# Two attention layers with an expert mixture and a spiking feed-forward

A Trainium2 kernel in raw Bass, and a series of changes to it. Each change is traced through the code, then its result is given.

The kernel runs two layers over eight groups of two batches. Layer 0 is attention with rotation and routed experts. In layer 1 each group passes through a front (moments, projections), a 40-slot attention pass and a tail (output projection, feed-forward, spiking steps) that spreads over the following turns. Every engine has its own instruction stream; in layer 1 PE, ACT, DVE and Pool build theirs from generators that name slots, and `in_turn` sorts the tail steps by slot. PE fills PSUM banks, ACT and DVE split results into float16 high and low parts, Pool does powers and spike counts, and SP moves data by DMA. Order between engines comes only from semaphores: `Signal` counts events, and `Banks` counts fills and reads of PSUM banks.

## The kernel

This version passes the check below. Parts that the changes do not touch are left out, as marked.

~~~python
from contextlib import ExitStack
import numpy as np
import concourse.bass as bass
from concourse import mybir
F32 = mybir.dt.float32
F16 = mybir.dt.float16
ALU = mybir.AluOpType
ACT = mybir.ActivationFunctionType
AX_X = mybir.AxisListType.X
P = 128
NB, SEQ, D = 16, 256, 256
DT = D // P
PAIR = 2
T = PAIR * SEQ
TT = T // P
GROUPS = NB // PAIR
EXPERTS, SHARED = 32, 4
CHUNKS = EXPERTS + SHARED
FC = 8
TOP_GROUPS, TOP_K = 4, 6
EXPERT_GROUPS = 8
ROUTED_SCALE = 2.5
HEADS, HD = 16, 16
STEPS, BETA, THRESHOLD = 5, 0.9, 1.0
EPS = 1e-5
SX = 16.0
SW = 256.0
SR = 8.0
SV = 16.0
SM = 16.0
SF = 1.0 / 16.0
BIG = 1.0e30
WEIGHTS = {}
# ... lines 34 to 39 left out
STAGES = 3
# ... lines 41 to 44 left out
ROUNDS = (7, 2)
STAGE = tuple(-(-c // (r * STAGES)) for c, r in zip(_cols, ROUNDS))
WCOLS = tuple(n * r * STAGES for n, r in zip(STAGE, ROUNDS))
CONSTS = {}
CCOLS = 0
# ... lines 50 to 53 left out
HEAD = 4
# ... lines 55 to 58 left out
    def at(self, g, event):
        return HEAD + g * len(self.events) + self.events.index(event) + 1
def wait(eng, sem, value):
    if not isinstance(value, int) or value > 0:
        eng.wait_ge(sem, value)
class Banks:
    def __init__(self, banks, full, read, steps):
        self.banks, self.full, self.read, self.steps = banks, full, read, list(steps)
    def bank(self, step):
        return self.banks[self.steps.index(step) % len(self.banks)]
    def reader(self, step):
        return self.read[self.steps.index(step) % len(self.banks)]
# ... lines 71 to 75 left out
    def wait_free(self, eng, g, step):
        wait(eng, self.reader(step), self.read_at(g, step, 0))
    def wait_full(self, eng, g, step):
        eng.wait_ge(self.full, self.full_at(g, step))
    def wait_read(self, eng, g, step):
        eng.wait_ge(self.reader(step), self.read_at(g, step))
# ... lines 82 to 108 left out
def build(nc, x, ctx, gates, weights0, weights1, consts, ebias, bqk, bv, bo, x_mid, den_mid, out):
    with ExitStack() as whole:
        sem = lambda name: whole.enter_context(nc.semaphore(name))
        psum = [whole.enter_context(nc.psum_tensor(f"bank{b}", [P, 512], F32)) for b in range(8)]
        def sb(name, shape, dt=F32, to=whole):
            return to.enter_context(nc.sbuf_tensor(name, shape, dt))
# ... lines 115 to 146 left out
            def _(sp):
                for t, src in ((table[:, :], consts), (bias_qk[:, :], bqk),
                               (bias_e[:, :], ebias.partition_broadcast(P)),
                               (bias_v[:, :], bv.partition_broadcast(P)),
                               (bias_o[:, :], bo.partition_broadcast(P)),
                               (gate_in[:, :], gates.partition_broadcast(P))):
                    sp.dma_start(t, src).then_inc(consts_in, 16)
                for s in range(STAGES):
                    sp.dma_start(stage[:, s, 0:STAGE[0]], weights0[:, s * STAGE[0]:(s + 1) * STAGE[0]]) \
                      .then_inc(loaded[s], 16)
                for k, src, before, rounds in packs:
                    n = STAGE[k]
                    with sp.Fori(1 if k == 0 else 0, rounds) as i:
                        for s in range(STAGES):
                            sp.wait_ge(split, (i + before) * STAGES + s - STAGES + 1)
                            sp.dma_start(stage[:, s, 0:n], src[:, bass.ds(i * (STAGES * n) + s * n, n)]) \
                              .then_inc(loaded[s], 16)
            @block.scalar
            def _(act):
                act.wait_ge(consts_in, 6 * 16)
                nc.scalar.activation(tanh_g[:, :], gate_in[:, :], ACT.Tanh).then_inc(tanh_done, 1)
                for k, _, before, rounds in packs:
                    n = STAGE[k]
                    with act.Fori(0, rounds) as i:
                        for s in range(STAGES):
                            act.wait_ge(loaded[s], (i + before) * 16 + 16)
                            nc.scalar.activation(w_hi[k][:, bass.ds(i * (STAGES * n) + s * n, n)], stage[:, s, 0:n],
                                                 ACT.Copy, scale=SW).then_inc(rounded, 1)
            @block.vector
            def _(dve):
                nc.vector.memset(minus_half[:, :], -0.5).then_inc(setup_done, 1)
                dve.wait_ge(consts_in, 6 * 16)
                nc.vector.tensor_copy(pick16[:, :], const("pick")).then_inc(setup_done, 1)
                dve.wait_ge(tanh_done, 1)
                for k, undo in enumerate((1 / SV, 1 / SW, 1.0, 1 / STEPS)):
                    nc.vector.tensor_scalar(step_of[:, k:k + 1], tanh_g[:, k:k + 1], undo, None, ALU.mult) \
                      .then_inc(setup_done, 1)
                for k, _, before, rounds in packs:
                    n = STAGE[k]
                    with dve.Fori(0, rounds) as i:
                        for s in range(STAGES):
                            dve.wait_ge(rounded, (i + before) * STAGES + s + 1)
                            cols = bass.ds(i * (STAGES * n) + s * n, n)
                            nc.vector.scalar_tensor_tensor(out=w_lo[k][:, cols], in0=stage[:, s, 0:n], scalar=SW,
                                                           in1=w_hi[k][:, cols], op0=ALU.mult, op1=ALU.subtract) \
                              .then_inc(split, 1)
# ... lines 193 to 213 left out
        with ExitStack() as first:
# ... lines 215 to 254 left out
            FILL = {"ctx0": 0, "ctx1": 0, "k0": 2, "k1": 3, "v0": 4, "v1": 5, "x0": 7, "x1": 7, "q0": 9, "q1": 10,
# ... lines 256 to 282 left out
            def attend_sp(sp, i, j):
# ... lines 284 to 287 left out
                if not isinstance(g, int) or g > 0:
                    ring.wait_full(sp, g - 1, "ctx1")
                sp.dma_start(ctx_tok[:, :, :], ctx[2 * i + j]).then_inc(ctx_in, 16)
            def attend_pe(pe, i, j):
# ... lines 292 to 374 left out
                def high(step, hi, scale):
                    yield FILL[step]
                    ring.wait_full(act, g, step)
                    nc.scalar.activation(hi, ring.bank(step)[:, :], ACT.Copy, scale=scale).then_inc(hi_done.sem, 1)
# ... lines 379 to 405 left out
            def moments_of(dve, sig, src):
# ... lines 407 to 412 left out
                nc.vector.tensor_scalar(var_eps[:, :], moments[:, :, 1], EPS, None, ALU.add).then_inc(sig.sem, 1)
            def normalise(dve, sig, k, rs, g, src):
                dve.wait_ge(rs.sem, rs.at(g, f"{k}"))
                for tt in range(TT):
                    ins = nc.vector.tensor_scalar(xn[:, tt, :], src[:, tt, :], moments[:, tt, 0:1], rstd[:, tt:tt + 1],
                                                  ALU.subtract, ALU.mult)
                ins.then_inc(sig.sem, 1)
            def low_of_bank(dve, rg, sig, g, step, key, hi, lo, scale, cols=slice(None), rows=slice(None)):
                dve.wait_ge(sig.sem, sig.at(g, key))
                nc.vector.scalar_tensor_tensor(out=lo, in0=rg.bank(step)[rows, cols], scalar=scale, in1=hi,
                                               op0=ALU.mult, op1=ALU.subtract).then_inc(rg.reader(step), 1)
            def attend_dve(dve, i, j):
                p, g = j, 2 * i + j
                def low(step, hi, lo, scale):
                    yield FILL[step]
                    low_of_bank(dve, ring, hi_done, g, step, step, hi, lo, scale)
                def turn(s):
                    cos = const(f"c{s}").unsqueeze(1).to_broadcast([P, PAIR, SEQ])
                    sin = const(f"s{s}").unsqueeze(1).to_broadcast([P, PAIR, SEQ])
                    for m, (fa, fb) in enumerate(((cos, sin), (sin, cos))):
                        yield FILL[f"{s}{m}"]
                        ring.wait_full(dve, g, f"{s}{m}")
                        src = ring.bank(f"{s}{m}")[:, :].rearrange("p (b t) -> p b t", b=PAIR)
                        for n, f in enumerate((fa, fb)):
                            ins = nc.vector.tensor_tensor(
                                rot[s][:, 2 * m + n, :].rearrange("p (b t) -> p b t", b=PAIR), src, f, ALU.mult)
                        ins.then_inc(ring.reader(f"{s}{m}"), 1)
                def values(n):
                    yield from low(f"v{n}", v_hi[:, 2 * n:2 * n + 2, :].rearrange("p t d -> p (t d)"),
# ... lines 442 to 495 left out
            def router(dve, g):
                V = nc.vector
                def done(ins):
                    dve.drain()
                yield
# ... lines 501 to 545 left out
            def attend_pool(pool, i, j):
                g = 2 * i + j
                def power(k):
                    pool.wait_ge(norm.sem, norm.at(g, f"var{k}"))
                    nc.gpsimd.tensor_tensor(rstd[:, :], var_eps[:, :], minus_half[:, :], ALU.pow) \
                      .then_inc(rsqrt.sem, 1)
                def turn(s):
                    for m in range(2):
                        ring.wait_read(pool, g, f"{s}{m}")
                    nc.gpsimd.tensor_tensor(rot[s][:, 0, :], rot[s][:, 0, :], rot[s][:, 2, :], ALU.subtract)
                    nc.gpsimd.tensor_tensor(rot[s][:, 1, :], rot[s][:, 1, :], rot[s][:, 3, :], ALU.add) \
                      .then_inc(turned.sem, 1)
# ... lines 558 to 660 left out
            def _(sp):
                attend_sp(sp, 0, 0)
                attend_sp(sp, 0, 1)
                with sp.Fori(0, GROUPS // 2 - 1) as i:
                    for j in range(2):
                        experts_sp(sp, i, j)
                        attend_sp(sp, i + 1, j)
                for j in range(2):
                    experts_sp(sp, GROUPS // 2 - 1, j)
                for j in range(2):
                    sp.wait_ge(x_out[j], 16 * (GROUPS // 2))
            @block.tensor
            def _(pe):
                pe.wait_ge(preset, 1)
                both(pe, attend_pe, experts_pe)
            @block.scalar
            def _(act):
                both(act, attend_act, experts_act)
            @block.vector
            def _(dve):
                for p in range(2):
                    nc.vector.memset(comb_t[p][64:96, :], 0.0)
                nc.vector.memset(g_pad[:, :, EXPERT_GROUPS:], BIG)
                nc.vector.memset(e_pad[:, :, EXPERTS:], BIG).then_inc(preset, 1)
                dve.wait_ge(preset, 1)
                both(dve, attend_dve, experts_dve)
            @block.gpsimd
            def _(pool):
                for s in (norm, rsqrt, hi_done, lo_done, turned, combined, up_done, relu_done, cb_done, gated_done,
                          hid_done, hid_hi_done, hid_lo_done, down_done, x_done):
                    pool.sem_inc(s.sem, HEAD)
                for s in ring.read:
                    pool.sem_inc(s, HEAD)
                both(pool, attend_pool, experts_pool)
        layer0.close()
        with ExitStack() as second:
# ... lines 697 to 709 left out
            q_stack, k_stack = ([sb(f"{n}_stack{b}", [P, HEADS, SEQ], F16, second) for b in range(PAIR)] for n in "qk")
            row_max = sb("row_max", [P, 2, HEADS], to=second)
            max_hi, max_lo = (sb(f"max_{n}", [HEADS, SEQ], F16, second) for n in ("hi", "lo"))
            NPR = 4
            prob = sb("prob", [P, NPR, 2, SEQ], to=second)
# ... lines 715 to 725 left out
            drive, leak, spike, spikes = (sb(n, [P, TT * D], to=second) for n in ("drive", "leak", "spike", "spikes"))
            mem = [sb(f"mem{k}", [P, TT * D], to=second) for k in range(2)]
            acc, ubank = psum[0:2], psum[2]
            heads = range(HEADS)
            ROW = HEADS + 4
            SLOTS = PAIR * ROW
            MAX = tuple(b * ROW for b in range(PAIR))
            TURN = tuple(b * ROW + HEADS for b in range(PAIR))
            MIX_LAG = 2
            firsts = Banks(psum[3:4], sem("b_first_full"), [sem("b_first_read")],
                           [s for b in range(PAIR) for s in (*(f"{b}max{h}" for h in heads), f"{b}turn")])
            seconds = Banks(psum[4:6], sem("b_second_full"), [sem(f"b_second_read{b}") for b in range(2)],
                            [f"{b}exp{h}" for b in range(PAIR) for h in heads])
            FRONT = {"ctx0": 3, "ctx1": 4, "k0": 6, "k1": 8, "x0": 11, "x1": 12, "q0": 14, "q1": 16,
                     "v0": 18, "v1": 20}
            front = Banks(psum[6:7], sem("b_front_full"), [sem("b_front_read")], list(FRONT))
            MIXED = tuple((b + 2) * ROW for b in range(PAIR))
            WO = (MIXED[1] + 1, MIXED[1] + 6)
            NORM, F_AT, UP_AT, UP_STEP, DOWN_LAG = WO[1] + 1, WO[1] + 5, WO[1] + 7, 4, 5
            DRIVE_AT = UP_AT + UP_STEP * (FC - 1) + DOWN_LAG + 1
            FIRE_STEP = 4
            def fire_slot(k, c):
                return DRIVE_AT + 1 + FIRE_STEP * (2 * (k - 2) + c) // 2
            FIRED_AT = DRIVE_AT + 1 + FIRE_STEP * STEPS
            tail = Banks(psum[7:8], sem("b_tail_full"), [sem("b_tail_read")],
                         ["wo0", "wo1", "f0", "f1"] + [f"up{f}" for f in range(FC)])
            TAIL_TURNS = FIRED_AT // SLOTS
            x_in, ctx_in, res_in, x_out = (sem(f"b_{n}") for n in ("x_in", "ctx_in", "res_in", "x_out"))
            norm = Signal(sem("b_norm"), ["var0", "xn0"])
            norm_f = Signal(sem("b_norm_f"), ["var0", "xn0"])
            rsqrt, rsqrt_f = Signal(sem("b_rsqrt"), ["0"]), Signal(sem("b_rsqrt_f"), ["0"])
            front_hi = Signal(sem("b_front_hi"), ["ctx0", "ctx1", "k0", "k1", "x0", "x1", "q0", "q1"])
            front_lo = Signal(sem("b_front_lo"), ["k0", "k1", "q0", "q1"])
            values = Signal(sem("b_values"), range(TT))
            stacked = [sem(f"b_stacked{b}") for b in range(PAIR)]
            STACKED = 6 * 16
            max_high = Signal(sem("b_max_high"), ["0max", "1max"])
            max_stacked = sem("b_max_stacked")
            mixing = Signal(sem("b_mixing"), [f"{b}head{h}" for b in range(PAIR) for h in heads])
# ... lines 765 to 787 left out
            def exists(g, first=0):
                return not isinstance(g, int) or first <= g < GROUPS
            def groups(eng, front_of, attention_of, tail_of):
                def beside(g, p):
                    sides = [tail_of(eng, g - turn, (p + turn) % 2, turn)
                             for turn in range(TAIL_TURNS, 0, -1) if exists(g - turn)]
                    if exists(g + 1):
                        sides.append(front_of(eng, g + 1, 1 - p))
                    run(attention_of(eng, g, p), *sides)
                run(iter(()), front_of(eng, 0, 0))
                for g in range(TAIL_TURNS):
                    beside(g, g % 2)
                with eng.Fori(0, (GROUPS - 1 - TAIL_TURNS) // 2) as i:
                    for k in range(TAIL_TURNS, TAIL_TURNS + 2):
                        beside(i * 2 + k, k % 2)
                for g in range(GROUPS - 1, GROUPS + TAIL_TURNS):
                    beside(g, g % 2)
            def in_turn(turn, steps):
                for slot, work, *args in sorted(steps, key=lambda s: s[0]):
                    if slot // SLOTS == turn:
                        yield slot % SLOTS
                        work(*args)
            def load(sp, g):
                sp.dma_start(ctx_tok[:, :, :], ctx[g]).then_inc(ctx_in, 16)
                sp.dma_start(x_tok[:, :, :], x_mid[g]).then_inc(x_in, 16)
            def stack(sp, g, p, b):
                for stack, first_tile, roles in ((k_stack, 0, (qk_hi, qk_hi, qk_lo)), (q_stack, 2, (qk_hi, qk_lo, qk_hi))):
                    for r, part in enumerate(roles):
                        sp.dma_start(stack[b][r * HD:(r + 1) * HD, :, :],
                                     part[p][:, first_tile:first_tile + 2, b * SEQ:(b + 1) * SEQ]).then_inc(stacked[b], 16)
            def stack_max(sp, g, b):
                firsts.wait_read(sp, g, f"{b}turn")
                sp.dma_start(q_stack[b][96:97, :, :], max_hi[:, :]).then_inc(max_stacked, 16)
                sp.dma_start(q_stack[b][97:98, :, :], max_lo[:, :]).then_inc(max_stacked, 16)
            def invert(sp, g, b):
                n = g * PAIR + b + 1
                sp.wait_ge(mix_read.sem, mix_read.at(g, f"{b}1"))
                sp.dma_start(den[:, :], mixed[HD:HD + 97:32, :, :]).then_inc(den_in, 16)
                sp.wait_ge(inverted.sem, inverted.at(g, b))
                sp.dma_start(den_mid[b].rearrange("c (r k) -> (c r) k", k=den.shape[1]), den_inv[:, :]).then_inc(den_saved, 16)
                sp.wait_ge(den_saved, 16 * n)
                for c in range(4):
                    sp.dma_start(inverse[32 * c:32 * c + 32, :, :].rearrange("p n q -> p (n q)"),
                                 den_mid[b, c].partition_broadcast(32)).then_inc(inverse_in, 16)
            @block.sync
            def _(sp):
                sp.wait_ge(preset, 1)
                load(sp, 0)
                def stacks(g, p, b):
                    sp.wait_ge(front_lo.sem, front_lo.at(g, "q1"))
                    if exists(g - 1):
                        sp.sem_inc(passed, 1)
                        seconds.wait_full(sp, g - 1, f"{b}exp{HEADS - 1}")
                    stack(sp, g, p, b)
                def beside(g, p):
                    if exists(g - 1):
                        stack_max(sp, g - 1, 0)
                    if exists(g - 2):
                        wait(sp, x_out, HEAD + 16 * (g - 3))
                        sp.dma_start(x_res[p][:, :, :], x_mid[g - 2]).then_inc(res_in, 16)
                    if exists(g + 1):
                        sp.wait_ge(norm.sem, norm.at(g, "xn0"))
                        sp.sem_inc(passed, 1)
                        front.wait_full(sp, g, "ctx1")
                        load(sp, g + 1)
                    if exists(g - 2):
                        invert(sp, g - 2, 1)
                    if exists(g):
                        stacks(g, p, 0)
                    if exists(g - 1):
                        stack_max(sp, g - 1, 1)
                        invert(sp, g - 1, 0)
                    if exists(g):
                        stacks(g, p, 1)
                    if exists(g - 3):
                        sp.wait_ge(fired.sem, fired.at(g - 3, 0))
                        sp.dma_start(out[g - 3], x_res[1 - p][:, :, :]).then_inc(x_out, 16)
                for g in range(TAIL_TURNS):
                    beside(g, g % 2)
                with sp.Fori(0, (GROUPS - 1 - TAIL_TURNS) // 2) as i:
                    for k in range(TAIL_TURNS, TAIL_TURNS + 2):
                        beside(i * 2 + k, k % 2)
                for g in range(GROUPS - 1, GROUPS + 3):
                    beside(g, g % 2)
                sp.wait_ge(x_out, HEAD + 16 * GROUPS)
            def front_pe(pe, g, p):
# ... lines 874 to 896 left out
                for n in range(2):
                    yield FRONT[f"v{n}"]
                    b = fill(f"v{n}")
                    for half in range(2):
# ... lines 901 to 906 left out
            def attention_pe(pe, g, p):
                def maxima(b, h):
                    if h == 0:
                        pe.wait_ge(stacked[b], (g + 1) * STACKED)
                    firsts.wait_free(pe, g, f"{b}max{h}")
                    bank = firsts.bank(f"{b}max{h}")
                    for qt in range(2):
                        mm = pe.matmul(bank[:, qt * SEQ:(qt + 1) * SEQ], q_stack[b][0:96, h, qt * P:(qt + 1) * P],
                                       k_stack[b][0:96, h, :], start=True, stop=True)
                    mm.then_inc(firsts.full, 1)
                def turn(b):
                    firsts.wait_free(pe, g, f"{b}turn")
                    bank = firsts.bank(f"{b}turn")
                    for qt in range(2):
                        mm = pe.transpose(bank[0:HEADS, qt * P:(qt + 1) * P], row_max[:, qt, :], ident)
                    mm.then_inc(firsts.full, 1)
                def scores(g, b, h):
                    if h == 0:
                        pe.wait_ge(max_stacked, (g * PAIR + b + 1) * 32)
                    seconds.wait_free(pe, g, f"{b}exp{h}")
                    bank = seconds.bank(f"{b}exp{h}")
                    for kt in range(2):
                        mm = pe.matmul(bank[:, kt * SEQ:(kt + 1) * SEQ], k_stack[b][0:98, h, kt * P:(kt + 1) * P],
                                       q_stack[b][0:98, h, :], start=True, stop=True)
                    mm.then_inc(seconds.full, 1)
                def mix(g, p, b, h):
                    n, half, c = h // 8, (h // 4) % 2, h % 4
                    if h == 0:
                        pe.wait_ge(values.sem, values.at(g, 2 * b + 1))
                    if h % 8 == 0:
                        pe.wait_ge(mix_read.sem, mix_read.at(g, f"{b}{n}") - 1)
                    seconds.wait_read(pe, g, f"{b}exp{h}")
                    for kt in range(2):
                        mm = pe.matmul(ubank[32 * c:32 * c + 32, half * SEQ:(half + 1) * SEQ],
# ... lines 941 to 963 left out
            def tail_pe(pe, g, p, turn):
                def turn_f(dt):
                    if dt == 0:
                        pe.wait_ge(norm_f.sem, norm_f.at(g, "xn0"))
                    tail.wait_free(pe, g, f"f{dt}")
                    transposes(pe, tail.bank(f"f{dt}"), xn, dt).then_inc(tail.full, 1)
# ... lines 970 to 974 left out
                def down(f):
# ... lines 976 to 978 left out
                    for tt in range(TT):
                        hi, lo = (h[:, f % 2, tt * P:(tt + 1) * P] for h in (hid_hi, hid_lo))
                        for n, (a, b) in enumerate(parts3(hi, lo, weight(w_hi, "proj", f * D, D),
                                                          weight(w_lo, "proj", f * D, D))):
                            mm = pe.matmul(acc[tt // 2][:, (tt % 2) * D:(tt % 2 + 1) * D], a, b,
                                           start=f == 0 and n == 0 and tt % 2 == 0,
                                           stop=f == FC - 1 and n == 2, skip_group_check=True)
                    mm.then_inc(down_done.sem, 1)
                yield from in_turn(turn, [(WO[b], project_out, pe, g, b) for b in range(PAIR)]
                                   + [(F_AT + dt, turn_f, dt) for dt in range(DT)]
                                   + [(UP_AT + UP_STEP * f, up, f) for f in range(FC)]
                                   + [(UP_AT + UP_STEP * f + DOWN_LAG, down, f) for f in range(FC)])
            @block.tensor
            def _(pe):
                pe.wait_ge(preset, 1)
                groups(pe, front_pe, attention_pe, tail_pe)
            def front_act(act, g, p):
                def high(step, hi):
                    yield FRONT[step]
                    front.wait_full(act, g, step)
                    nc.scalar.activation(hi, front.bank(step)[:, :], ACT.Copy, scale=SX).then_inc(front_hi.sem, 1)
                def biased(first, s, n):
                    for m in range(2):
                        yield FRONT[f"{s}{m}"]
                        front.wait_full(act, g, f"{s}{m}")
                        nc.scalar.activation(qk[:, m, :], front.bank(f"{s}{m}")[:, :], ACT.Identity,
# ... lines 1005 to 1017 left out
            def attention_act(act, g, p):
# ... lines 1019 to 1022 left out
                for s in range(SLOTS):
                    b, h = divmod(s, ROW)
                    gb, bb = (g, 0) if b == 1 else (g - 1, 1)
                    if exists(gb):
# ... lines 1027 to 1029 left out
                        if h in heads:
                            seconds.wait_full(act, gb, f"{bb}exp{h}")
                            act.wait_ge(mixing.sem, mixing.at(gb, f"{bb}head{h}") - NPR)
                            nc.scalar.activation(prob[:, h % NPR, :, :], seconds.bank(f"{bb}exp{h}")[:, :],
                                                 ACT.Exp, scale=float(HD) ** -0.5) \
                              .then_inc(seconds.reader(f"{bb}exp{h}"), 1)
                    if exists(g) and h == HEADS:
                        firsts.wait_full(act, g, f"{b}turn")
                        wait(act, max_stacked, (g * PAIR + b) * 32)
                        nc.scalar.activation(max_hi[:, :], firsts.bank(f"{b}turn")[0:HEADS, 0:SEQ], ACT.Copy,
                                             scale=-1 / SM).then_inc(max_high.sem, 1)
                    yield
            def tail_act(act, g, p, turn):
                def high_att(b):
                    act.wait_ge(att_done.sem, att_done.at(g, b))
                    nc.scalar.activation(att_hi[:, :, :], att[:, :, :], ACT.Copy).then_inc(att_high.sem, 1)
                def high_f(dt):
                    tail.wait_full(act, g, f"f{dt}")
                    nc.scalar.activation(xf_hi[:, dt, :], tail.bank(f"f{dt}")[:, :], ACT.Copy, scale=SX) \
# ... lines 1049 to 1054 left out
                def high(f):
                    act.wait_ge(hid_done.sem, hid_done.at(g, f))
                    act.wait_ge(down_done.sem, down_done.at(g, f) - 2)
                    nc.scalar.activation(hid_hi[:, f % 2, :], hid[:, f % 2, :], ACT.Copy).then_inc(hid_hi_done.sem, 1)
                def drive_out():
                    act.wait_ge(down_done.sem, down_done.at(g, FC - 1))
                    act.wait_ge(fired.sem, fired.at(g, 0) - 1)
                    for n in range(2):
                        nc.scalar.activation(drive[:, n * 2 * D:(n + 1) * 2 * D], acc[n][:, :], ACT.Copy,
                                             scale=1 / (SW * SF)).then_inc(driven.sem, 1)
                def square(f):
                    tail.wait_read(act, g, f"up{f}")
                    act.wait_ge(hid_lo_done.sem, hid_lo_done.at(g, f) - 2)
                    nc.scalar.activation(hid[:, f % 2, :], relu[:, f % 2, :], ACT.Square).then_inc(hid_done.sem, 1)
                yield from in_turn(turn, [(MIXED[b] + 3 + b, high_att, b) for b in range(PAIR)]
                                   + [(F_AT + dt, high_f, dt) for dt in range(DT)]
                                   + [(UP_AT + UP_STEP * f, rectify, f) for f in range(FC)]
                                   + [(UP_AT + UP_STEP * f + 1, square, f) for f in range(FC)]
                                   + [(UP_AT + UP_STEP * f + 2, high, f) for f in range(FC)]
                                   + [(DRIVE_AT, drive_out)])
            @block.scalar
            def _(act):
                groups(act, front_act, attention_act, tail_act)
            V = nc.vector
            def front_dve(dve, g, p):
                def low(step, hi, lo):
                    yield FRONT[step]
                    low_of_bank(dve, front, front_hi, g, step, step, hi, lo, SX)
                def low_qk(first, s):
                    for m in range(2):
                        yield FRONT[f"{s}{m}"]
                        dve.wait_ge(front_hi.sem, front_hi.at(g, f"{s}{m}"))
                        V.tensor_tensor(qk_lo[p][:, first + m, :], qk[:, m, :], qk_hi[p][:, first + m, :], ALU.subtract) \
                         .then_inc(front_lo.sem, 1)
                for dt in range(DT):
                    yield from low(f"ctx{dt}", ct_hi[:, dt, :], ct_lo[:, dt, :])
                yield FRONT["k0"]
                dve.wait_ge(x_in, 16 * (g + 1))
                moments_of(dve, norm, x_tok)
                yield from low_qk(0, "k")
                yield FRONT["k1"] + 1
                normalise(dve, norm, 0, rsqrt, g, x_tok)
                for dt in range(DT):
                    yield from low(f"x{dt}", xt_hi[:, dt, :], xt_lo[:, dt, :])
                yield from low_qk(2, "q")
                for n in range(2):
                    yield FRONT[f"v{n}"]
                    front.wait_full(dve, g, f"v{n}")
                    if n == 0:
                        wait(dve, mixing.sem, mixing.at(g - 2, f"1head{HEADS - 1}"))
                    for half in range(2):
                        ins = V.scalar_tensor_tensor(
                            out=v_one[p][:, 2 * n + half, :, 0:HD],
                            in0=front.bank(f"v{n}")[:, half * D:(half + 1) * D].rearrange("p (h d) -> p h d", h=HEADS),
                            scalar=1 / (SX * SW), in1=bias_v[:, :].rearrange("p (h d) -> p h d", h=HEADS),
                            op0=ALU.mult, op1=ALU.add).then_inc(values.sem, 1)
                    dve.wait_ge(values.sem, values.at(g, 2 * n + 1))
                    dve.sem_inc(front.reader(f"v{n}"), 1)
            def attention_dve(dve, g, p):
                for s in range(SLOTS):
                    b, h = divmod(s, ROW)
                    if exists(g) and h in heads:
                        firsts.wait_full(dve, g, f"{b}max{h}")
                        V.tensor_reduce(row_max[:, :, h], firsts.bank(f"{b}max{h}")[:, :].rearrange("p (q k) -> p q k", q=2),
                                        AX_X, ALU.max).then_inc(firsts.reader(f"{b}max{h}"), 1)
                    if exists(g) and h == HEADS:
                        low_of_bank(dve, firsts, max_high, g, f"{b}turn", f"{b}max", max_hi[:, :], max_lo[:, :],
                                    -1 / SM, cols=slice(0, SEQ), rows=slice(0, HEADS))
                    yield
            def tail_dve(dve, g, p, turn):
                xs = x_res[p][:, :, :].rearrange("p t d -> p (t d)")
                def invert(b):
                    dve.wait_ge(den_in, 16 * (g * PAIR + b + 1))
                    V.reciprocal(den_inv[:, :], den[:, :]).then_inc(inverted.sem, 1)
                def divide(b):
                    dve.wait_ge(inverse_in, 64 * (g * PAIR + b + 1))
                    dve.wait_ge(att_low.sem, att_low.at(g, b) - 1)
                    V.tensor_tensor(att[:, :, :], mixed[:, :, :], inverse[:, :, :], ALU.mult).then_inc(att_done.sem, 1)
                def low_att(b):
                    dve.wait_ge(att_high.sem, att_high.at(g, b))
                    V.tensor_tensor(att_lo[:, :, :].rearrange("p n q -> p (n q)"), att[:, :, :].rearrange("p n q -> p (n q)"),
                                    att_hi[:, :, :].rearrange("p n q -> p (n q)"), ALU.subtract).then_inc(att_low.sem, 1)
                def add_attention(b):
                    tail.wait_full(dve, g, f"wo{b}")
                    V.scalar_tensor_tensor(out=proj[:, :, :], in0=tail.bank(f"wo{b}")[:, :].rearrange("p (q d) -> p q d", q=2),
# ... lines 1140 to 1145 left out
                    V.scalar_tensor_tensor(out=rows, in0=proj[:, :, :], scalar=step_of[:, 2:3], in1=rows,
                                           op0=ALU.mult, op1=ALU.add).then_inc(x_mixed.sem, 1)
                def moments_f():
                    dve.wait_ge(x_mixed.sem, x_mixed.at(g, 1))
                    moments_of(dve, norm_f, x_res[p])
                def low_f(dt):
                    low_of_bank(dve, tail, tail_hi, g, f"f{dt}", f"f{dt}", xf_hi[:, dt, :], xf_lo[:, dt, :], SX)
                def low_hid(f):
# ... lines 1154 to 1166 left out
                    if k > 3:
                        dve.wait_ge(counted.sem, counted.at(g, (k - 2, c)))
                    V.scalar_tensor_tensor(out=mem[k % 2][:, cols], in0=before[:, cols], scalar=THRESHOLD,
                                           in1=leak[:, cols], op0=ALU.is_gt, op1=ALU.subtract, reverse1=True) \
                     .then_inc(potential.sem, 1)
                def add_spikes():
                    dve.wait_ge(counted.sem, counted.at(g, (STEPS, 1)))
                    V.scalar_tensor_tensor(out=xs, in0=spikes[:, :], scalar=step_of[:, 3:4], in1=xs,
                                           op0=ALU.mult, op1=ALU.add).then_inc(fired.sem, 1)
                yield from in_turn(turn, [(MIXED[b] + b, invert, b) for b in range(PAIR)]
                                   + [(MIXED[b] + 3 + b, divide, b) for b in range(PAIR)]
                                   + [(MIXED[b] + 4 + b, low_att, b) for b in range(PAIR)]
                                   + [(WO[b], add_attention, b) for b in range(PAIR)]
                                   + [(NORM, moments_f), (NORM + 2, normalise, dve, norm_f, 0, rsqrt_f, g, x_res[p])]
                                   + [(F_AT + dt, low_f, dt) for dt in range(DT)]
                                   + [(UP_AT + UP_STEP * f + 3, low_hid, f) for f in range(FC)]
                                   + [(fire_slot(k, c), integrate, k, c) for k in range(2, STEPS + 1) for c in range(2)]
                                   + [(FIRED_AT, add_spikes)])
            @block.vector
            def _(dve):
                for t in (*q_stack, *k_stack):
                    V.memset(t[:, :, :].bitcast(F32), 0.0)
                dve.drain()
                for t in k_stack:
                    V.memset(t[96:98, :, :], SM)
                for t in v_one:
                    ins = V.memset(t[:, :, :, :], 1.0)
                ins.then_inc(preset, 1)
                groups(dve, front_dve, attention_dve, tail_dve)
            def power(pool, sig, rs, g):
                pool.wait_ge(sig.sem, sig.at(g, "var0"))
                nc.gpsimd.tensor_tensor(rstd[:, :], var_eps[:, :], minus_half[:, :], ALU.pow).then_inc(rs.sem, 1)
            def front_pool(pool, g, p):
                yield FRONT["k0"]
                power(pool, norm, rsqrt, g)
            def tail_pool(pool, g, p, turn):
                def count(k, c):
                    cols = slice(c * 2 * D, (c + 1) * 2 * D)
                    if k == 1:
# ... lines 1206 to 1208 left out
                        pool.sem_inc(pool_passed, 1)
                        nc.gpsimd.tensor_scalar(spikes[:, cols], drive[:, cols], THRESHOLD, None, ALU.is_gt) \
                          .then_inc(counted.sem, 1)
                    else:
# ... lines 1213 to 1215 left out
                        pool.sem_inc(pool_passed, 1)
                        nc.gpsimd.tensor_scalar(spike[:, cols], mem[k % 2][:, cols], THRESHOLD, None, ALU.is_gt) \
                          .then_inc(over.sem, 1)
                        pool.wait_ge(over.sem, over.at(g, (k, c)))
                        nc.gpsimd.tensor_tensor(spikes[:, cols], spikes[:, cols], spike[:, cols], ALU.add) \
                          .then_inc(counted.sem, 1)
                yield from in_turn(turn, [(NORM, power, pool, norm_f, rsqrt_f, g)]
                                   + [(DRIVE_AT + 1, count, 1, c) for c in range(2)]
                                   + [(fire_slot(k, c), count, k, c) for k in range(2, STEPS + 1) for c in range(2)])
            @block.gpsimd
            def _(pool):
                for s in heads_start:
                    pool.sem_inc(s.sem, HEAD)
                for s in (*firsts.read, *seconds.read, *front.read, *tail.read, x_out):
                    pool.sem_inc(s, HEAD)
                groups(pool, front_pool, lambda pool, g, p: iter(range(SLOTS)), tail_pool)
def kernel(**inputs):
    import concourse.bacc as _bacc
    from concourse.bass_utils import run_bass_kernel_spmd as _run
    a = {k: np.asarray(v) for k, v in inputs.items()}
    def tokens(v):
        return np.ascontiguousarray(v.reshape(GROUPS, TT, P, D).transpose(0, 2, 1, 3))
    def rows(w, cols=None):
        w = w if cols is None else w[:, cols]
        return w.reshape(DT, P, -1).transpose(1, 0, 2).reshape(P, -1)
    def up(w):
        return w.reshape(-1, P, DT, P).transpose(3, 0, 2, 1).reshape(P, -1)
    def down(w):
        return w.reshape(D, -1, P).transpose(2, 1, 0).reshape(P, -1)
    halves = np.concatenate([np.arange(0, D, 2), np.arange(1, D, 2)])
    by_place = np.arange(D).reshape(HEADS // 2, 2, HD).transpose(1, 2, 0).reshape(D)
    wo = a["L1_xattn_wo"].reshape(4, 4, HD, D).transpose(1, 2, 0, 3)
    wo_rows = np.zeros((4, 2 * HD, 4, D), np.float32)
    wo_rows[:, :HD] = wo
    packed = (
        [rows(a["L0_xattn_Wq"], halves), rows(a["L0_xattn_Wk"], halves), rows(a["L0_xattn_Wv"]),
         rows(a["L0_ffn_gate_w"].T),
         up(np.concatenate([a["L0_ffn_up_w"].reshape(EXPERTS * P, D), a["L0_ffn_shared_up_w"]])),
         a["L0_ffn_down_w"].transpose(2, 0, 1).reshape(P, -1), down(a["L0_ffn_shared_down_w"])],
        [rows(a["L1_xattn_wq"], by_place), rows(a["L1_xattn_wk"], by_place), rows(a["L1_xattn_wv"]),
         wo_rows.reshape(P, 4 * D), up(a["L1_ffn_W_fc"]), down(a["L1_ffn_W_proj"])],
    )
    for ws, n in zip(packed, WCOLS):
        ws.append(np.zeros((P, n - sum(w.shape[1] for w in ws)), np.float32))
    bqk = np.stack([a[n][by_place].reshape(2, P) for n in ("L1_xattn_bq", "L1_xattn_bk")]).reshape(4, P).T
    arrays = {
        "x": tokens(a["x"]), "ctx": tokens(a["ctx_1024"]),
        "gates": np.stack([a["g_xattn"], a["g_ffn"]], axis=1).reshape(4),
        "weights0": np.concatenate(packed[0], axis=1), "weights1": np.concatenate(packed[1], axis=1),
        "consts": constants(),
        "ebias": a["L0_ffn_e_bias"], "bqk": bqk, "bv": a["L1_xattn_bv"], "bo": a["L1_xattn_bo"],
    }
    arrays = {f"in_{k}": np.ascontiguousarray(v) for k, v in arrays.items()}
    nc = _bacc.Bacc("TRN2", target_bir_lowering=False, num_devices=1)
    aps = [nc.dram_tensor(k, v.shape, F32, kind="ExternalInput").ap() for k, v in arrays.items()]
    x_mid = nc.dram_tensor("x_mid", (GROUPS, P, TT, D), F32, kind="Internal").ap()
    out = nc.dram_tensor("out_x", (GROUPS, P, TT, D), F32, kind="ExternalOutput").ap()
    den_mid = nc.dram_tensor("den_mid", (PAIR, 4, 4 * SEQ), F32, kind="Internal").ap()
    build(nc, *aps, x_mid, den_mid, out)
    r = _run(nc, [arrays], core_ids=[0])
    got = r.results[0]["out_x"]
    return got.reshape(GROUPS, P, TT, D).transpose(0, 2, 1, 3).reshape(NB, SEQ, D)
~~~

## The check

Each version is built for the chip and then run in the instruction-level simulator with its race detector on. The run must end, and the outputs must be finite and agree with the reference within bounds. A version can fail by a data race (a PSUM bank conflict among them), a semaphore race, a deadlock, NaN or inf, wrong values, a read of memory that it has not written, or a refusal by the build. The simulator fills memory that was never written with NaN and refuses most reads of bytes that still belong to an earlier tile.

## Change 1, to the kernel above

~~~diff
--- before.py
+++ after.py
@@ -915,7 +915,8 @@
                                        k_stack[b][0:96, h, :], start=True, stop=True)
                     mm.then_inc(firsts.full, 1)
                 def turn(b):
-                    firsts.wait_free(pe, g, f"{b}turn")
+                    for h in (HEADS - 2, HEADS - 1):
+                        firsts.wait_read(pe, g, f"{b}max{h}")
                     bank = firsts.bank(f"{b}turn")
                     for qt in range(2):
                         mm = pe.transpose(bank[0:HEADS, qt * P:(qt + 1) * P], row_max[:, qt, :], ident)
@@ -985,7 +986,7 @@
                                            stop=f == FC - 1 and n == 2, skip_group_check=True)
                     mm.then_inc(down_done.sem, 1)
                 yield from in_turn(turn, [(WO[b], project_out, pe, g, b) for b in range(PAIR)]
-                                   + [(F_AT + dt, turn_f, dt) for dt in range(DT)]
+                                   + [(F_AT + 2 * dt, turn_f, dt) for dt in range(DT)]
                                    + [(UP_AT + UP_STEP * f, up, f) for f in range(FC)]
                                    + [(UP_AT + UP_STEP * f + DOWN_LAG, down, f) for f in range(FC)])
             @block.tensor
~~~

The PE `turn` now waits on the reads of the last two maxima instead of `wait_free`, and PE issues `turn_f` two slots apart instead of one. Two things are to be checked: whether those waits cover every reduction into `row_max` and the last read of the `firsts` bank, and whether `high_f(1)` and `low_f(1)`, at `F_AT + 1`, hold back nothing that PE needs before `turn_f(1)`.

`firsts` has one bank, `psum[3]`, and one reader. Each `V.tensor_reduce` into `row_max[:, :, h]` adds one to that reader on completion, and a group makes 34 reads: 16 heads and one turn per batch. The wait for head 15 asks for 16 reads of the group in batch 0 and 33 in batch 1, exactly those before the turn's own read; head 14 asks for one less. All 16 columns are written and the bank is read out before the transposes start.

`F_AT` is 71, so `turn_f(1)` runs at slot 73, which is slot 33 of turn 1, while `high_f(1)` and `low_f(1)` wait for it in slot 32. `tail.wait_free` for `f1` needs `low_f(0)`, in slot 31. The bank of `0exp13` needs ACT's read of `0exp11`, in slot 31. `1max13` needs the reduction of `1max12`, in DVE slot 32. PE, ACT and DVE use the same `run`: with attention first, that reduction precedes `low_f(1)`; with the sides first, `turn_f(1)` precedes `1max13`. `up(0)`, also at slot 73, is listed after `turn_f`, and the sort is stable. Neither order closes a circle.

Verdict: it passes the check.

Result: the version passed the check.

## Change 2, to the kernel above

~~~diff
--- before.py
+++ after.py
@@ -736,14 +736,14 @@
                            [s for b in range(PAIR) for s in (*(f"{b}max{h}" for h in heads), f"{b}turn")])
             seconds = Banks(psum[4:6], sem("b_second_full"), [sem(f"b_second_read{b}") for b in range(2)],
                             [f"{b}exp{h}" for b in range(PAIR) for h in heads])
-            FRONT = {"ctx0": 3, "ctx1": 4, "k0": 6, "k1": 8, "x0": 11, "x1": 12, "q0": 14, "q1": 16,
-                     "v0": 18, "v1": 20}
+            FRONT = {s: 2 + 2 * n for n, s in enumerate(("ctx0", "ctx1", "k0", "k1", "x0", "x1", "q0", "q1", "v0", "v1"))}
             front = Banks(psum[6:7], sem("b_front_full"), [sem("b_front_read")], list(FRONT))
             MIXED = tuple((b + 2) * ROW for b in range(PAIR))
-            WO = (MIXED[1] + 1, MIXED[1] + 6)
-            NORM, F_AT, UP_AT, UP_STEP, DOWN_LAG = WO[1] + 1, WO[1] + 5, WO[1] + 7, 4, 5
+            DIVIDE = (MIXED[0] + 5, MIXED[1] + 6)
+            WO = (DIVIDE[1] - 1, DIVIDE[1] + 3)
+            NORM, F_AT, UP_AT, UP_STEP, DOWN_LAG = WO[1] + 2, WO[1] + 5, WO[1] + 8, 4, 6
             DRIVE_AT = UP_AT + UP_STEP * (FC - 1) + DOWN_LAG + 1
-            FIRE_STEP = 4
+            FIRE_STEP = 3
             def fire_slot(k, c):
                 return DRIVE_AT + 1 + FIRE_STEP * (2 * (k - 2) + c) // 2
             FIRED_AT = DRIVE_AT + 1 + FIRE_STEP * STEPS
@@ -985,7 +985,7 @@
                                            stop=f == FC - 1 and n == 2, skip_group_check=True)
                     mm.then_inc(down_done.sem, 1)
                 yield from in_turn(turn, [(WO[b], project_out, pe, g, b) for b in range(PAIR)]
-                                   + [(F_AT + dt, turn_f, dt) for dt in range(DT)]
+                                   + [(F_AT + 2 * dt, turn_f, dt) for dt in range(DT)]
                                    + [(UP_AT + UP_STEP * f, up, f) for f in range(FC)]
                                    + [(UP_AT + UP_STEP * f + DOWN_LAG, down, f) for f in range(FC)])
             @block.tensor
@@ -1066,8 +1066,8 @@
                     tail.wait_read(act, g, f"up{f}")
                     act.wait_ge(hid_lo_done.sem, hid_lo_done.at(g, f) - 2)
                     nc.scalar.activation(hid[:, f % 2, :], relu[:, f % 2, :], ACT.Square).then_inc(hid_done.sem, 1)
-                yield from in_turn(turn, [(MIXED[b] + 3 + b, high_att, b) for b in range(PAIR)]
-                                   + [(F_AT + dt, high_f, dt) for dt in range(DT)]
+                yield from in_turn(turn, [(DIVIDE[b], high_att, b) for b in range(PAIR)]
+                                   + [(F_AT + 2 * dt, high_f, dt) for dt in range(DT)]
                                    + [(UP_AT + UP_STEP * f, rectify, f) for f in range(FC)]
                                    + [(UP_AT + UP_STEP * f + 1, square, f) for f in range(FC)]
                                    + [(UP_AT + UP_STEP * f + 2, high, f) for f in range(FC)]
@@ -1078,11 +1078,11 @@
             V = nc.vector
             def front_dve(dve, g, p):
                 def low(step, hi, lo):
-                    yield FRONT[step]
+                    yield FRONT[step] + 1
                     low_of_bank(dve, front, front_hi, g, step, step, hi, lo, SX)
                 def low_qk(first, s):
                     for m in range(2):
-                        yield FRONT[f"{s}{m}"]
+                        yield FRONT[f"{s}{m}"] + 1
                         dve.wait_ge(front_hi.sem, front_hi.at(g, f"{s}{m}"))
                         V.tensor_tensor(qk_lo[p][:, first + m, :], qk[:, m, :], qk_hi[p][:, first + m, :], ALU.subtract) \
                          .then_inc(front_lo.sem, 1)
@@ -1098,7 +1098,7 @@
                     yield from low(f"x{dt}", xt_hi[:, dt, :], xt_lo[:, dt, :])
                 yield from low_qk(2, "q")
                 for n in range(2):
-                    yield FRONT[f"v{n}"]
+                    yield FRONT[f"v{n}"] + 1
                     front.wait_full(dve, g, f"v{n}")
                     if n == 0:
                         wait(dve, mixing.sem, mixing.at(g - 2, f"1head{HEADS - 1}"))
@@ -1174,11 +1174,11 @@
                     V.scalar_tensor_tensor(out=xs, in0=spikes[:, :], scalar=step_of[:, 3:4], in1=xs,
                                            op0=ALU.mult, op1=ALU.add).then_inc(fired.sem, 1)
                 yield from in_turn(turn, [(MIXED[b] + b, invert, b) for b in range(PAIR)]
-                                   + [(MIXED[b] + 3 + b, divide, b) for b in range(PAIR)]
-                                   + [(MIXED[b] + 4 + b, low_att, b) for b in range(PAIR)]
-                                   + [(WO[b], add_attention, b) for b in range(PAIR)]
-                                   + [(NORM, moments_f), (NORM + 2, normalise, dve, norm_f, 0, rsqrt_f, g, x_res[p])]
-                                   + [(F_AT + dt, low_f, dt) for dt in range(DT)]
+                                   + [(DIVIDE[b], divide, b) for b in range(PAIR)]
+                                   + [(DIVIDE[b] + 1, low_att, b) for b in range(PAIR)]
+                                   + [(WO[b] + 1, add_attention, b) for b in range(PAIR)]
+                                   + [(NORM, moments_f), (NORM + 1, normalise, dve, norm_f, 0, rsqrt_f, g, x_res[p])]
+                                   + [(F_AT + 2 * dt + 1, low_f, dt) for dt in range(DT)]
                                    + [(UP_AT + UP_STEP * f + 3, low_hid, f) for f in range(FC)]
                                    + [(fire_slot(k, c), integrate, k, c) for k in range(2, STEPS + 1) for c in range(2)]
                                    + [(FIRED_AT, add_spikes)])
~~~

The change respaces the front and tail slots, places `divide`, `high_att` and `low_att` by a new `DIVIDE`, and moves several DVE steps one slot later. Two things are to be checked: whether the front and tail never overlap in their use of `xn`, `rstd` and `var_eps`, and whether `project_out` for batch 0 has read `att_hi` and `att_lo` before batch 1 overwrites them.

`front_dve` writes `var_eps` at slot 6 and `xn` at 9; PE transposes `xn` at 10 and 12, and DVE's `low` for `x1`, at 13, waits for those reads through `front_hi`. In the tail `NORM` is 71, slot 31 of turn 1, `normalise` is at 32, `turn_f` at 34 and 36, `low_f(1)` at 37. Each user closes on DVE before the other starts there, so the three buffers never overlap.

`DIVIDE` is (45, 66) and `WO` is (65, 69). DVE's slot 66 holds `divide` for batch 1 and `add_attention` for batch 0; the sort is by slot only, and `divide` is listed first. It waits on `inverse_in` and on `att_low` of batch 0, and neither depends on `project_out` for batch 0, at PE slot 65. ACT's `high_att` then waits on `att_done` alone.

In groups 0 to 6 `seconds.wait_full` still ties ACT to PE in those slots. Group 7's tail turn 1 runs in `beside(8, 0)`, where `exists(gb)` fails from slot 20, so ACT overwrites `att_hi` unordered with PE's reads.

Verdict: it fails with a data race.

Result: the version failed with a data race.

~~~text
RaceCondition: Single-core race (core 0)
WRITE(att_hi) without proper synchronization with prior op READ(att_hi) which is PE instruction #9922, but this WRITE is only synchronized with PE instructions through #9920.
Prior Instruction I-12821 :  PE Matmult out=[dt.float32@bank7_set:[[512, 128], [1, 256]]] in=[dt.float16@w1_lo_set+1536:[[6660, 128], [1, 256]], dt.float16@att_hi_set:[[1024, 128], [1, 128]]] start_tensor_calc=False stop_tensor_calc=False tile_size=(128, 128) tile_position=(0, 0) 
Current Instruction I-14692 : ACT Activation wait:S[b_att_done]>=20 out=[dt.float16@att_hi_set:[[1024, 128], [1, 1024]]] in=[dt.float32@att_set:[[1024, 128], [1, 1024]], 0, 1, 0] func=ActivationFunctionType.Copy  update:S[b_att_high]++1
~~~

## Change 3, on top of change 1

~~~diff
--- before.py
+++ after.py
@@ -732,21 +732,21 @@
             MAX = tuple(b * ROW for b in range(PAIR))
             TURN = tuple(b * ROW + HEADS for b in range(PAIR))
             MIX_LAG = 2
-            firsts = Banks(psum[3:4], sem("b_first_full"), [sem("b_first_read")],
+            firsts = Banks(psum[3:5], sem("b_first_full"), [sem(f"b_first_read{b}") for b in range(2)],
                            [s for b in range(PAIR) for s in (*(f"{b}max{h}" for h in heads), f"{b}turn")])
-            seconds = Banks(psum[4:6], sem("b_second_full"), [sem(f"b_second_read{b}") for b in range(2)],
+            seconds = Banks(psum[5:6], sem("b_second_full"), [sem("b_second_read")],
                             [f"{b}exp{h}" for b in range(PAIR) for h in heads])
-            FRONT = {"ctx0": 3, "ctx1": 4, "k0": 6, "k1": 8, "x0": 11, "x1": 12, "q0": 14, "q1": 16,
-                     "v0": 18, "v1": 20}
+            FRONT = {s: 2 + 2 * n for n, s in enumerate(("ctx0", "ctx1", "k0", "k1", "x0", "x1", "q0", "q1", "v0", "v1"))}
             front = Banks(psum[6:7], sem("b_front_full"), [sem("b_front_read")], list(FRONT))
             MIXED = tuple((b + 2) * ROW for b in range(PAIR))
-            WO = (MIXED[1] + 1, MIXED[1] + 6)
-            NORM, F_AT, UP_AT, UP_STEP, DOWN_LAG = WO[1] + 1, WO[1] + 5, WO[1] + 7, 4, 5
+            DIVIDE = (MIXED[0] + 5, MIXED[1] + 6)
+            WO = (DIVIDE[1] - 1, DIVIDE[1] + 3)
+            NORM, F_AT, UP_AT, UP_STEP, DOWN_LAG = WO[1] + 2, WO[1] + 5, WO[1] + 8, 4, 6
             DRIVE_AT = UP_AT + UP_STEP * (FC - 1) + DOWN_LAG + 1
-            FIRE_STEP = 4
+            FIRE_STEP = 3
             def fire_slot(k, c):
-                return DRIVE_AT + 1 + FIRE_STEP * (2 * (k - 2) + c) // 2
-            FIRED_AT = DRIVE_AT + 1 + FIRE_STEP * STEPS
+                return DRIVE_AT + 4 + FIRE_STEP * (2 * (k - 2) + c) // 2
+            FIRED_AT = fire_slot(STEPS, 1) + 2
             tail = Banks(psum[7:8], sem("b_tail_full"), [sem("b_tail_read")],
                          ["wo0", "wo1", "f0", "f1"] + [f"up{f}" for f in range(FC)])
             TAIL_TURNS = FIRED_AT // SLOTS
@@ -831,8 +831,8 @@
                                  den_mid[b, c].partition_broadcast(32)).then_inc(inverse_in, 16)
             @block.sync
             def _(sp):
-                sp.wait_ge(preset, 1)
                 load(sp, 0)
+                sp.wait_ge(preset, 1 + PAIR)
                 def stacks(g, p, b):
                     sp.wait_ge(front_lo.sem, front_lo.at(g, "q1"))
                     if exists(g - 1):
@@ -991,7 +991,7 @@
                                    + [(UP_AT + UP_STEP * f + DOWN_LAG, down, f) for f in range(FC)])
             @block.tensor
             def _(pe):
-                pe.wait_ge(preset, 1)
+                pe.wait_ge(preset, 1 + PAIR)
                 groups(pe, front_pe, attention_pe, tail_pe)
             def front_act(act, g, p):
                 def high(step, hi):
@@ -1067,8 +1067,8 @@
                     tail.wait_read(act, g, f"up{f}")
                     act.wait_ge(hid_lo_done.sem, hid_lo_done.at(g, f) - 2)
                     nc.scalar.activation(hid[:, f % 2, :], relu[:, f % 2, :], ACT.Square).then_inc(hid_done.sem, 1)
-                yield from in_turn(turn, [(MIXED[b] + 3 + b, high_att, b) for b in range(PAIR)]
-                                   + [(F_AT + dt, high_f, dt) for dt in range(DT)]
+                yield from in_turn(turn, [(DIVIDE[b], high_att, b) for b in range(PAIR)]
+                                   + [(F_AT + 2 * dt, high_f, dt) for dt in range(DT)]
                                    + [(UP_AT + UP_STEP * f, rectify, f) for f in range(FC)]
                                    + [(UP_AT + UP_STEP * f + 1, square, f) for f in range(FC)]
                                    + [(UP_AT + UP_STEP * f + 2, high, f) for f in range(FC)]
@@ -1079,11 +1079,11 @@
             V = nc.vector
             def front_dve(dve, g, p):
                 def low(step, hi, lo):
-                    yield FRONT[step]
+                    yield FRONT[step] + 1
                     low_of_bank(dve, front, front_hi, g, step, step, hi, lo, SX)
                 def low_qk(first, s):
                     for m in range(2):
-                        yield FRONT[f"{s}{m}"]
+                        yield FRONT[f"{s}{m}"] + 1
                         dve.wait_ge(front_hi.sem, front_hi.at(g, f"{s}{m}"))
                         V.tensor_tensor(qk_lo[p][:, first + m, :], qk[:, m, :], qk_hi[p][:, first + m, :], ALU.subtract) \
                          .then_inc(front_lo.sem, 1)
@@ -1185,13 +1185,13 @@
                                    + [(FIRED_AT, add_spikes)])
             @block.vector
             def _(dve):
-                for t in (*q_stack, *k_stack):
+                for t in k_stack:
                     V.memset(t[:, :, :].bitcast(F32), 0.0)
                 dve.drain()
                 for t in k_stack:
                     V.memset(t[96:98, :, :], SM)
                 for t in v_one:
-                    ins = V.memset(t[:, :, :, :], 1.0)
+                    ins = V.memset(t[:, :, :, HD:], 1.0)
                 ins.then_inc(preset, 1)
                 groups(dve, front_dve, attention_dve, tail_dve)
             def power(pool, sig, rs, g):
@@ -1229,6 +1229,8 @@
                     pool.sem_inc(s.sem, HEAD)
                 for s in (*firsts.read, *seconds.read, *front.read, *tail.read, x_out):
                     pool.sem_inc(s, HEAD)
+                for t in q_stack:
+                    nc.gpsimd.memset(t[:, :, :].bitcast(F32), 0.0).then_inc(preset, 1)
                 groups(pool, front_pool, lambda pool, g, p: iter(range(SLOTS)), tail_pool)
 def kernel(**inputs):
     import concourse.bacc as _bacc
~~~

The change gives `firsts` two banks and `seconds` one, moves tail slots, moves the `q_stack` memsets to Pool, and raises the `preset` waits to `1 + PAIR`. Two things are to be checked: whether `preset` at that count proves that every memset has finished, and whether `project_out` for batch 0 has read `att_hi` and `att_lo` before `high_att` and `low_att` rewrite them for batch 1.

In this block DVE adds one to `preset` with its last `v_one` memset, behind the `k_stack` memsets on its queue, and Pool adds one per `q_stack` memset, two in all. The count of 3 needs all of them, and DVE no longer touches `q_stack`. `load(sp, 0)` ahead of the wait writes only `ctx_tok` and `x_tok`.

`WO` is (65, 69), but `tail_dve` keeps `divide` at 43 and 64 and `low_att` at 44 and 65. `divide` for batch 1 thus comes before `add_attention` for batch 0, at 65, the DVE step that waits for `wo0`. Its own waits, `inverse_in` and `att_low` of batch 0, say nothing of `project_out` for batch 0, at PE slot 65. ACT's `high_att` at 66 waits on `att_done` alone.

While a next group exists, `seconds.wait_full` also holds ACT behind PE. Group 7's turn 1 runs in `beside(8, 0)`, where `exists(gb)` fails from slot 20, so `att_hi` is rewritten unordered with PE's reads. `att_lo` has the same fault, but `low_att` waits for `att_high` and comes second.

Verdict: it fails with a data race.

Result: the version failed with a data race.

~~~text
RaceCondition: Single-core race (core 0)
WRITE(att_hi) without proper synchronization with prior op READ(att_hi) which is PE instruction #9922, but this WRITE is only synchronized with PE instructions through #9920.
Prior Instruction I-12833 :  PE Matmult out=[dt.float32@bank7_set:[[512, 128], [1, 256]]] in=[dt.float16@w1_lo_set+1536:[[6660, 128], [1, 256]], dt.float16@att_hi_set:[[1024, 128], [1, 128]]] start_tensor_calc=False stop_tensor_calc=False tile_size=(128, 128) tile_position=(0, 0) 
Current Instruction I-14704 : ACT Activation wait:S[b_att_done]>=20 out=[dt.float16@att_hi_set:[[1024, 128], [1, 1024]]] in=[dt.float32@att_set:[[1024, 128], [1, 1024]], 0, 1, 0] func=ActivationFunctionType.Copy  update:S[b_att_high]++1
~~~

## Change 4, to the kernel above

~~~diff
--- before.py
+++ after.py
@@ -732,24 +732,24 @@
             MAX = tuple(b * ROW for b in range(PAIR))
             TURN = tuple(b * ROW + HEADS for b in range(PAIR))
             MIX_LAG = 2
-            firsts = Banks(psum[3:4], sem("b_first_full"), [sem("b_first_read")],
+            firsts = Banks(psum[3:5], sem("b_first_full"), [sem(f"b_first_read{b}") for b in range(2)],
                            [s for b in range(PAIR) for s in (*(f"{b}max{h}" for h in heads), f"{b}turn")])
-            seconds = Banks(psum[4:6], sem("b_second_full"), [sem(f"b_second_read{b}") for b in range(2)],
+            seconds = Banks(psum[5:6], sem("b_second_full"), [sem("b_second_read")],
                             [f"{b}exp{h}" for b in range(PAIR) for h in heads])
-            FRONT = {"ctx0": 3, "ctx1": 4, "k0": 6, "k1": 8, "x0": 11, "x1": 12, "q0": 14, "q1": 16,
-                     "v0": 18, "v1": 20}
+            FRONT = {s: 2 + 2 * n for n, s in enumerate(("ctx0", "ctx1", "k0", "k1", "x0", "x1", "q0", "q1", "v0", "v1"))}
             front = Banks(psum[6:7], sem("b_front_full"), [sem("b_front_read")], list(FRONT))
             MIXED = tuple((b + 2) * ROW for b in range(PAIR))
-            WO = (MIXED[1] + 1, MIXED[1] + 6)
-            NORM, F_AT, UP_AT, UP_STEP, DOWN_LAG = WO[1] + 1, WO[1] + 5, WO[1] + 7, 4, 5
+            DIVIDE = (MIXED[0] + 5, MIXED[1] + 6)
+            WO = (DIVIDE[1] - 1, DIVIDE[1] + 3)
+            NORM, F_AT, UP_AT, UP_STEP, DOWN_LAG = WO[1] + 2, WO[1] + 5, WO[1] + 8, 4, 6
             DRIVE_AT = UP_AT + UP_STEP * (FC - 1) + DOWN_LAG + 1
-            FIRE_STEP = 4
+            FIRE_STEP = 3
             def fire_slot(k, c):
-                return DRIVE_AT + 1 + FIRE_STEP * (2 * (k - 2) + c) // 2
-            FIRED_AT = DRIVE_AT + 1 + FIRE_STEP * STEPS
+                return DRIVE_AT + 4 + FIRE_STEP * (2 * (k - 2) + c) // 2
+            FIRED_AT = fire_slot(STEPS, 1) + 2
             tail = Banks(psum[7:8], sem("b_tail_full"), [sem("b_tail_read")],
                          ["wo0", "wo1", "f0", "f1"] + [f"up{f}" for f in range(FC)])
-            TAIL_TURNS = FIRED_AT // SLOTS
+            TAIL_TURNS = (FIRED_AT + 1) // SLOTS
             x_in, ctx_in, res_in, x_out = (sem(f"b_{n}") for n in ("x_in", "ctx_in", "res_in", "x_out"))
             norm = Signal(sem("b_norm"), ["var0", "xn0"])
             norm_f = Signal(sem("b_norm_f"), ["var0", "xn0"])
~~~

The change gives `firsts` two banks and `seconds` one, and recomputes the slot constants, leaving the engine functions as they were. Two things are to be checked: whether the `wait_free` in `turn` proves that every head's reduction into `row_max` has finished, and whether `project_out` for batch 0 has read `att_hi` and `att_lo` before batch 1 overwrites them.

`firsts` now has `psum[3]` and `psum[4]` with one reader each, both picked by the step's index modulo 2. `0max14` has index 14, `0max15` index 15 and `0turn` index 16, so `0turn` shares its bank and reader with `0max14`. Its `wait_free` counts the eight even heads on `b_first_read0`. The reduction of `0max15` writes `row_max[:, :, 15]` and adds to `b_first_read1`, which `turn(0)` does not wait on. The transposes read `row_max[:, qt, :]`, all 16 columns. PE may therefore read once head 14 is reduced, while DVE, which waits only for `firsts.wait_full` of head 15, writes column 15 with no order against that read. The turn can take a maximum for head 15 that is old or was never written.

`WO[0]` becomes 65 for `project_out` and `add_attention` of batch 0, while `divide` and `high_att` of batch 1 keep `MIXED[b] + 3 + b`, which is 64. Nothing then holds the rewrite of `att_hi` behind PE's reads, a second fault. It is met later: the tail starts at slot 40, in turn 1, and `0turn` of group 0 stands at slot 16 of turn 0.

Verdict: it fails with a data race.

Result: the version failed with a data race.

~~~text
RaceCondition: Single-core race (core 0)
WRITE(row_max) without proper synchronization with prior op READ(row_max) which is PE instruction #6595, but this WRITE is only synchronized with PE instructions through #6594.
Prior Instruction I-9143 :  PE Matmult wait:S[b_first_read0]>=12 out=[dt.float32@bank3_set:[[512, 16], [1, 128]]] in=[dt.float32@table_set:[[1824, 128], [1, 128]], dt.float32@row_max_set:[[32, 128], [1, 16]]] start_tensor_calc=True stop_tensor_calc=True is_transpose=True tile_size=(128, 32) tile_position=(0, 0) 
Current Instruction I-14892 : DVE TensorReduce wait:S[b_first_full]>=16 out=[dt.float32@row_max_set+15:[[32, 128], [16, 2]]] in=[dt.float32@bank4_set:[[512, 128], [256, 2], [1, 256]]] op=AluOpType.max axis=AxisListType.X  update:S[b_first_read1]++1
~~~

## Change 5, on top of change 1

~~~diff
--- before.py
+++ after.py
@@ -732,18 +732,18 @@
             MAX = tuple(b * ROW for b in range(PAIR))
             TURN = tuple(b * ROW + HEADS for b in range(PAIR))
             MIX_LAG = 2
-            firsts = Banks(psum[3:4], sem("b_first_full"), [sem("b_first_read")],
+            firsts = Banks(psum[3:5], sem("b_first_full"), [sem(f"b_first_read{b}") for b in range(2)],
                            [s for b in range(PAIR) for s in (*(f"{b}max{h}" for h in heads), f"{b}turn")])
-            seconds = Banks(psum[4:6], sem("b_second_full"), [sem(f"b_second_read{b}") for b in range(2)],
+            seconds = Banks(psum[5:6], sem("b_second_full"), [sem("b_second_read")],
                             [f"{b}exp{h}" for b in range(PAIR) for h in heads])
-            FRONT = {"ctx0": 3, "ctx1": 4, "k0": 6, "k1": 8, "x0": 11, "x1": 12, "q0": 14, "q1": 16,
-                     "v0": 18, "v1": 20}
+            FRONT = {s: 2 + 2 * n for n, s in enumerate(("ctx0", "ctx1", "k0", "k1", "x0", "x1", "q0", "q1", "v0", "v1"))}
             front = Banks(psum[6:7], sem("b_front_full"), [sem("b_front_read")], list(FRONT))
             MIXED = tuple((b + 2) * ROW for b in range(PAIR))
-            WO = (MIXED[1] + 1, MIXED[1] + 6)
-            NORM, F_AT, UP_AT, UP_STEP, DOWN_LAG = WO[1] + 1, WO[1] + 5, WO[1] + 7, 4, 5
+            DIVIDE = (MIXED[0] + 5, MIXED[1] + 6)
+            WO = (DIVIDE[1] - 1, DIVIDE[1] + 3)
+            NORM, F_AT, UP_AT, UP_STEP, DOWN_LAG = WO[1] + 2, WO[1] + 5, WO[1] + 8, 4, 6
             DRIVE_AT = UP_AT + UP_STEP * (FC - 1) + DOWN_LAG + 1
-            FIRE_STEP = 4
+            FIRE_STEP = 3
             def fire_slot(k, c):
                 return DRIVE_AT + 1 + FIRE_STEP * (2 * (k - 2) + c) // 2
             FIRED_AT = DRIVE_AT + 1 + FIRE_STEP * STEPS
@@ -1067,8 +1067,8 @@
                     tail.wait_read(act, g, f"up{f}")
                     act.wait_ge(hid_lo_done.sem, hid_lo_done.at(g, f) - 2)
                     nc.scalar.activation(hid[:, f % 2, :], relu[:, f % 2, :], ACT.Square).then_inc(hid_done.sem, 1)
-                yield from in_turn(turn, [(MIXED[b] + 3 + b, high_att, b) for b in range(PAIR)]
-                                   + [(F_AT + dt, high_f, dt) for dt in range(DT)]
+                yield from in_turn(turn, [(DIVIDE[b], high_att, b) for b in range(PAIR)]
+                                   + [(F_AT + 2 * dt, high_f, dt) for dt in range(DT)]
                                    + [(UP_AT + UP_STEP * f, rectify, f) for f in range(FC)]
                                    + [(UP_AT + UP_STEP * f + 1, square, f) for f in range(FC)]
                                    + [(UP_AT + UP_STEP * f + 2, high, f) for f in range(FC)]
@@ -1083,7 +1083,7 @@
                     low_of_bank(dve, front, front_hi, g, step, step, hi, lo, SX)
                 def low_qk(first, s):
                     for m in range(2):
-                        yield FRONT[f"{s}{m}"]
+                        yield FRONT[f"{s}{m}"] + 1
                         dve.wait_ge(front_hi.sem, front_hi.at(g, f"{s}{m}"))
                         V.tensor_tensor(qk_lo[p][:, first + m, :], qk[:, m, :], qk_hi[p][:, first + m, :], ALU.subtract) \
                          .then_inc(front_lo.sem, 1)
@@ -1099,7 +1099,7 @@
                     yield from low(f"x{dt}", xt_hi[:, dt, :], xt_lo[:, dt, :])
                 yield from low_qk(2, "q")
                 for n in range(2):
-                    yield FRONT[f"v{n}"]
+                    yield FRONT[f"v{n}"] + 1
                     front.wait_full(dve, g, f"v{n}")
                     if n == 0:
                         wait(dve, mixing.sem, mixing.at(g - 2, f"1head{HEADS - 1}"))
@@ -1174,12 +1174,12 @@
                     dve.wait_ge(counted.sem, counted.at(g, (STEPS, 1)))
                     V.scalar_tensor_tensor(out=xs, in0=spikes[:, :], scalar=step_of[:, 3:4], in1=xs,
                                            op0=ALU.mult, op1=ALU.add).then_inc(fired.sem, 1)
-                yield from in_turn(turn, [(MIXED[b] + b, invert, b) for b in range(PAIR)]
-                                   + [(MIXED[b] + 3 + b, divide, b) for b in range(PAIR)]
-                                   + [(MIXED[b] + 4 + b, low_att, b) for b in range(PAIR)]
-                                   + [(WO[b], add_attention, b) for b in range(PAIR)]
-                                   + [(NORM, moments_f), (NORM + 2, normalise, dve, norm_f, 0, rsqrt_f, g, x_res[p])]
-                                   + [(F_AT + dt, low_f, dt) for dt in range(DT)]
+                yield from in_turn(turn, [(WO[b] + 1, add_attention, b) for b in range(PAIR)]
+                                   + [(MIXED[b] + b, invert, b) for b in range(PAIR)]
+                                   + [(DIVIDE[b], divide, b) for b in range(PAIR)]
+                                   + [(DIVIDE[b] + 1, low_att, b) for b in range(PAIR)]
+                                   + [(NORM, moments_f), (NORM + 1, normalise, dve, norm_f, 0, rsqrt_f, g, x_res[p])]
+                                   + [(F_AT + 2 * dt + 1, low_f, dt) for dt in range(DT)]
                                    + [(UP_AT + UP_STEP * f + 3, low_hid, f) for f in range(FC)]
                                    + [(fire_slot(k, c), integrate, k, c) for k in range(2, STEPS + 1) for c in range(2)]
                                    + [(FIRED_AT, add_spikes)])
~~~

The change gives `firsts` two banks and `seconds` one, respaces the slots, and lists `add_attention` first among the DVE tail steps. Two things are to be checked: whether the two `wait_read` calls in `turn` cover every reduction into `row_max` across both banks, and whether `project_out` for batch 0 has read `att_hi` and `att_lo` before batch 1 overwrites them.

A group has 34 `firsts` steps over two banks, picked by index modulo 2, with 17 reads on each reader. In batch 0 heads 14 and 15 have indices 14 and 15, and the waits ask for eight reads on each reader: the even heads and the odd heads. In batch 1 they have indices 31 and 32, and the waits ask for 16 reads on the second reader and 17 on the first. Each reduction adds to its bank's reader on completion, so all 16 columns of `row_max` are in place. The turn's own bank, index 16 or 33, was last read by head 14, which is covered.

`WO` is (65, 69) and `DIVIDE` is (45, 66). DVE's slot 66 holds `add_attention` for batch 0 and `divide` for batch 1, and the stable sort keeps the listed order, `add_attention` first. It waits for `wo0`, which PE fills by `project_out` at 65; matmuls complete in program order, as the Trainium skill's TensorE page states. Only then does `divide` raise `att_done`, which releases `high_att` at 66 and, through `att_high`, `low_att` at 67.

Verdict: it passes the check.

Result: the version passed the check.

## Change 6, on top of change 5

~~~diff
--- before.py
+++ after.py
@@ -732,9 +732,9 @@
             MAX = tuple(b * ROW for b in range(PAIR))
             TURN = tuple(b * ROW + HEADS for b in range(PAIR))
             MIX_LAG = 2
-            firsts = Banks(psum[3:5], sem("b_first_full"), [sem(f"b_first_read{b}") for b in range(2)],
+            firsts = Banks(psum[3:4], sem("b_first_full"), [sem("b_first_read")],
                            [s for b in range(PAIR) for s in (*(f"{b}max{h}" for h in heads), f"{b}turn")])
-            seconds = Banks(psum[5:6], sem("b_second_full"), [sem("b_second_read")],
+            seconds = Banks(psum[4:6], sem("b_second_full"), [sem(f"b_second_read{b}") for b in range(2)],
                             [f"{b}exp{h}" for b in range(PAIR) for h in heads])
             FRONT = {s: 2 + 2 * n for n, s in enumerate(("ctx0", "ctx1", "k0", "k1", "x0", "x1", "q0", "q1", "v0", "v1"))}
             front = Banks(psum[6:7], sem("b_front_full"), [sem("b_front_read")], list(FRONT))
@@ -915,8 +915,7 @@
                                        k_stack[b][0:96, h, :], start=True, stop=True)
                     mm.then_inc(firsts.full, 1)
                 def turn(b):
-                    for h in (HEADS - 2, HEADS - 1):
-                        firsts.wait_read(pe, g, f"{b}max{h}")
+                    firsts.wait_free(pe, g, f"{b}turn")
                     bank = firsts.bank(f"{b}turn")
                     for qt in range(2):
                         mm = pe.transpose(bank[0:HEADS, qt * P:(qt + 1) * P], row_max[:, qt, :], ident)
@@ -1079,7 +1078,7 @@
             V = nc.vector
             def front_dve(dve, g, p):
                 def low(step, hi, lo):
-                    yield FRONT[step]
+                    yield FRONT[step] + 1
                     low_of_bank(dve, front, front_hi, g, step, step, hi, lo, SX)
                 def low_qk(first, s):
                     for m in range(2):
~~~

The change returns `firsts` to one bank and `seconds` to two, restores `wait_free` in `turn`, and moves the DVE front `low` one slot later. Two things are to be checked: whether that `wait_free` on `b_first_read` proves that all reductions into `row_max` have finished, and whether the later `low` keeps the slots of `front_dve` in order with no cycle of waits over the `front` bank.

`firsts` has one bank and one reader, so every reduction adds to the same `b_first_read`. In `turn`, `wait_free` passes 0 to `read_at` and asks for the reads ahead of the turn's own: 16 of the group's 34 in batch 0, and 33 in batch 1, which are 16 heads, one turn and 16 heads. That count is not reached without the reduction of head 15, so `row_max` is complete and the bank is read out.

`FRONT` runs from 2 to 20 in steps of 2. `front_dve` yields 3 and 5 for `ctx`, 6 for the moments, 7 and 9 for `k`, 9 for `normalise`, 11 and 13 for `x`, 15 and 17 for `q`, 19 and 21 for `v`, and never goes back. ACT's `high` reads a bank in the slot in which PE fills it. DVE's `low` at 3 needs ACT's slot 2 and frees the bank before PE's `ctx1` at 4; likewise 5 stands before 6, 11 before 12, 13 before 14. `x0` at 10 needs `xn` from 9. Each of these waits points to an earlier slot, or within a slot from ACT to PE, so no circle forms.

Verdict: it passes the check.

Result: the version passed the check.
